# A change to a kernel

A Trainium2 kernel in raw Bass. Each change is traced through the code before it is run; then its result is given, and at the end why.

## The inputs

From the reference program:

~~~python
kernel_name = 'mk_adaln_attn_ffn_d1_seqx_r8_e214e0'
~~~

The reference program's inputs, by name, type and shape:

~~~text
x: float32 [8, 128, 512]
itok_B_0_7: int32 [8]
itok_B_0_23: int32 [8]
L0_cond_W: float32 [512, 512]
L0_cond_Wr: float32 [8, 512]
L0_cond_A: float32 [8, 16, 512]
L0_cond_B: float32 [8, 512, 16]
L0_attn_up_w: float32 [128, 512]
L0_attn_gate_w: float32 [128, 512]
L0_attn_local_point: float32 [128]
L0_attn_local_approx_output: float32 [512, 128]
L0_attn_fuse_weight: float32 [512, 128, 6]
L0_attn_discount_factor: float32 [6]
L0_attn_ffn_gate_w: float32 [1248, 512]
L0_attn_ffn_up_w: float32 [1248, 512]
L0_attn_ffn_down_w: float32 [512, 1248]
L0_cond2_W: float32 [512, 512]
L0_cond2_b: float32 [512]
L0_cond2_lora_As: float32 [32, 512, 16]
L0_cond2_lora_Bs: float32 [32, 16, 512]
L0_ffn_w1: float32 [1376, 512]
L0_ffn_w3: float32 [1376, 512]
L0_ffn_w2: float32 [512, 1376]
L0_ffn_lora_A1: float32 [16, 512]
L0_ffn_lora_B1: float32 [1376, 16]
L0_ffn_lora_A3: float32 [16, 512]
L0_ffn_lora_B3: float32 [1376, 16]
L0_ffn_lora_A2: float32 [16, 1376]
L0_ffn_lora_B2: float32 [512, 16]
~~~

## The kernel

This version passes the check below. Parts that the changes do not touch are left out, as marked.

~~~python
from contextlib import ExitStack
import concourse.bass as bass
from concourse import mybir
ALU = mybir.AluOpType
ACT = mybir.ActivationFunctionType
AX = mybir.AxisListType
F32 = mybir.dt.float32
F32R = mybir.dt.float32r
I32 = mybir.dt.int32
BF16 = mybir.dt.bfloat16
P = 128
BATCH, SEQ, D = 8, 128, 512
TOKENS = BATCH * SEQ
HALVES = 2
N = TOKENS // HALVES
TILES = N // P
KC = D // P
EXPERTS, RANK = 8, 16
SLOTS = 32
ORDERS = 6
# ... lines 21 to 23 left out
SCALING = 2.0
# ... lines 25 to 36 left out
LO_A = slice(64, 96)
LO_B = slice(32, 64)
SU_LOADS = 6
S2_B = 3 * D
KB = TILES * RANK
TOP, BOTTOM = slice(0, KB), slice(KB, 2 * KB)
S_WR = 0
S_LP = S_WR + KC * EXPERTS
S_B2 = S_LP + 1
S_DISC = S_B2 + KC
S_REV = S_DISC + ORDERS
S_IOTA = S_REV + EXPERTS
S_MASK = S_IOTA + EXPERTS
S_ID = S_MASK + TILES
S_COLS = S_ID + P
FIRST = ([("x", 0, 0), ("w", 0, 0)] + [("x", 0, c) for c in range(1, KC)]
# ... lines 53 to 59 stand in the diff
F2 = 14
LAST, END = F2 - 1, len(BLOCKS) - 1
CHUNKS = (C1, 11)
TAIL = (8, 10)
POS = {(s, c): q for q, (s, kind, c) in enumerate(BLOCKS) if kind == "u"}
SLOT = [p % RING for p in range(P_FFN)]
P_ONE, P_TWO, BLOCK_PIECES = {}, {}, []
for _q in range(F2):
    for _n in range(2):
        (P_ONE, P_TWO)[_n][_q] = len(SLOT)
        BLOCK_PIECES.append((_n, _q))
        SLOT.append(((0, 1), (3, 2))[_q % 2][_n])
# ... lines 72 to 79 left out
P_END = len(SLOT)
# ... lines 81 to 83 left out
PART1 = (slice(0, 256), slice(1536, 1792))
PART2 = (slice(256, 1792), slice(0, 1536))
RAW1 = (slice(0, 256), slice(3840, 4096))
RAW2 = (slice(512, 2048), slice(2048, 3584))
# ... lines 88 to 111 left out
for _what in [("block", _q) for _q in range(F2, END + 1)] + [("piece", 0)]:
    MERGE[_what] = len(MERGE)
MERGED = {("block", F2): 1, ("block", F2 + 1): 2, ("piece", 0): 3}
SHORT_A, SHORT_B, SHORT_C, SHORT_E, SHORT_D = (2, 0), (3, 1), (7, 6), (4, 6), (5, 7)
# ... lines 116 to 119 left out
def build(nc, x, ids_b, slot_ids, small, pieces, parts, lora_a, lora_b, stk_up, out):
    with ExitStack() as ctx:
# ... lines 122 to 126 left out
        SLOT_BYTES = 2 * N * 4
        HT_AT, G_AT = AT, AT + 14 * SLOT_BYTES
        sb("arena", [P, 28 * SLOT_BYTES // 4])
        delta = sb("delta", [P, 2 * N])
        DELTA_AT = AT + 28 * SLOT_BYTES
        HT = nc.alloc_sbuf_tensor_at("HT", [P, 7, 2, 2, N], F32R, offset=HT_AT)
        G = nc.alloc_sbuf_tensor_at("G", [P, 14, 2, N], F32R, offset=G_AT)
        HF = nc.alloc_sbuf_tensor_at("HF", [P, HALVES, KC, N], F32, offset=HT_AT + T2 * 2 * SLOT_BYTES)
        HF2 = [nc.alloc_sbuf_tensor_at(f"HF2{g}", [P, 2, N], F32, offset=G_AT + g * SLOT_BYTES) for g in (5, 7, 9, 8)]
        X = sb("X", [P, HALVES, KC, N])
        WU = sb("WU", [P, 2, 2, PLANE], F32R)
        DW = G[:, 12:14]
        raw = sb("raw", [P, 8, N])
        T = sb("T", [P, 8, N])
# ... lines 141 to 143 left out
        SU = sb("SU", [KS, 4 * P], F32R)
        su_raw = sb("su_raw", [KS, 4 * P])
        WR = sb("WR", [P, KC, 2, EXPERTS], F32R)
# ... lines 147 to 163 left out
        PS = ctx.enter_context(nc.psum_tensor("PS", [P, 8, N], F32))
        PB = [PS[:, i, :] for i in range(8)]
        raw_flat = raw[:].rearrange("p a n -> p (a n)")
        wu_flat = WU[:].rearrange("p a b n -> p (a b n)")
        def wu_at(k):
            return wu_flat[:, k:k + 2 * N].rearrange("p (b n) -> p b n", b=2)
        XS = [[HT[:, T2 + k // 2, k % 2] for k in range(KC)], [G[:, KC + k] for k in range(KC)]]
        CW = [G[:, k] for k in range(KC)]
        CA, CB, UPW, GATEW = G[:, 8], G[:, 9], DW[:, 0], DW[:, 1]
        GATED = [G[:, 10], G[:, 11]]
        APW = [wu_at(2 * N * m) for m in range(ORDERS + 1)]
        TERM = [[G[:, 2 * m + h] for m in range(ORDERS + 1)] for h in range(HALVES)]
        H = [[HT[:, (B11, B21)[c // 2], c % 2] for c in range(KC)], [HT[:, (B12, B22)[c // 2], c % 2] for c in range(KC)]]
# ... lines 177 to 182 left out
        LT = T[0:2 * EXPERTS, 6:8, :]
        HFQ = [{B11: HF[:, 0, 0:2], B21: HF[:, 0, 2:4], B12: HF[:, 1, 0:2], B22: HF[:, 1, 2:4]},
               {B11: HF2[0][:], B21: HF2[1][:], B12: HF2[2][:], B22: HF2[3][:]}]
        LOGITS, LOWB, GATEST = (0, 2), (1, 6), (2, 0)
        LOGITST = LOGITS[0]
        BASE1 = ((3, 7, 4, 5), (0, 1, 2, 3))
        UPB, GATEB = (4, 6), (5, 7)
        APB = ((0, 1, 2, 3), (4, 5, 6, 7))
# ... lines 191 to 212 left out
        p1_done, p2_done, p3_done, p4_done = sem("p1_done"), sem("p2_done"), sem("p3_done"), sem("p4_done")
        p5_done, p6_done, p7_done = sem("p5_done"), sem("p6_done"), sem("p7_done")
        down1_done, down2_done = sem("down1_done"), sem("down2_done")
# ... lines 216 to 218 left out
        hi_w = sem("hi_w")
# ... lines 220 to 228 left out
        copied_ab, copied_bc, copied_e = sem("copied_ab"), sem("copied_bc"), sem("copied_e")
# ... lines 230 to 256 left out
        added_b, added_d = sem("added_b"), sem("added_d")
# ... lines 258 to 260 left out
        out_a, out_b, out_c, out_d = sem("out_a"), sem("out_b"), sem("out_c"), sem("out_d")
# ... lines 262 to 265 left out
        merged = sem("merged")
        delta_out, merged_in = sem("delta_out"), sem("merged_in")
        out_ready = sem("out_ready")
# ... lines 269 to 271 left out
        def raw_slot(p):
            k = (0, 1, 6, 7, 2, 3)[SLOT[p]]
            return raw[:, k, :]
# ... lines 275 to 301 left out
        def outputs(q):
            return 4 * side(q) + number(q) + 1
        def outputs_ab(q):
            return outputs(q) - side(q)
# ... lines 306 to 317 left out
        def a_free(q):
            return (silu[0], unit(*chunk_of(q)) + 1) if is_up(q) else (out_a, outputs_ab(q))
        def b_free(q):
            return (silu[1], unit(*chunk_of(q)) + 1) if is_up(q) else (out_b, outputs_ab(q))
        def c_free(q):
            return (g_mul[0], unit(*chunk_of(q)) + 1) if is_up(q) else (out_c, outputs(q))
# ... lines 324 to 329 left out
        def c_wait(q):
            return {0: (res_added, 2), F2: (hi_base, base2(1, 2))}.get(q) or c_free(q - 1)
        def e_wait(q):
            return {0: (res_added, 1), F2: (hi_base, base2(1, 3))}.get(q) or (copied_e, q)
# ... lines 334 to 346 left out
        def tail_g(s, c, h):
            return G[:, ((1, 7), (3, 5))[c - TAIL[s]][h]]
        def tail_w(j):
            return wu_at(2 * N * j)
        def tail_w2():
            return G[:, 3]
        block = ctx.enter_context(nc.Block())
        @block.sync
        def _(sp):
            for kind, h, c in FIRST:
                if kind == "x":
                    sp.dma_start(X[:, h, c, :], x[h, c]).then_inc(x_in[h][c], 16)
                else:
                    sp.dma_start(raw_slot(P_CW + c), pieces[P_CW + c]).then_inc(raw_in[SLOT[P_CW + c]], 16)
            for p in range(RING, PIECES):
# ... lines 362 to 367 left out
                if k == 0:
                    a11 = slice(256 * (q % 2), 256 * (q % 2) + 256)
                    sp.dma_start(raw_slot(p)[:, a11], pieces[p][:, a11]).then_inc(raw_in[SLOT[p]], 16)
                else:
                    sp.dma_start(raw_slot(p), pieces[p]).then_inc(raw_in[SLOT[p]], 16)
            for n, (h, c, cols, _) in enumerate(OUTPUTS):
                sp.wait_ge(out_ready, n + 1)
                sp.dma_start(out[h, c, :, cols], X[:, h, c, cols]).then_inc(out_done, 16)
            sp.wait_ge(out_done, 16 * len(OUTPUTS))
        @block.gpsimd
        def _(pool):
# ... lines 379 to 386 left out
            def sums_by_dma(q):
                k, n, at = q % 2, q // 2 + 1, SUM_AT[q % 2]
                pool.wait_ge(sum_in[k], 16 * n)
                pool.dma_start(raw_flat[:, at:at + 768], parts[q][:, 1024:1792], accum_op=ALU.add).then_inc(sum_two[k], 16)
# ... lines 391 to 400 left out
            def merge_by_dma(q):
# ... lines 402 to 404 left out
                pool.dma_start(merge_region(q), delta[:], accum_op=ALU.add).then_inc(merged_in, 16)
            for q in range(1, 3):
                su_load(q)
            for q in range(F2 + 2, END + 1):
# ... lines 409 to 412 left out
        def _(act):
            def copy(o, i):
                return nc.scalar.activation(o, i, ACT.Copy)
            def x_hi(h, c):
                act.wait_ge(x_in[h][c], 16)
                copy(XS[h][c][:, 0, :], X[:, h, c, :]).then_inc(hi_x, 1)
            def w_hi(p, dst):
                act.wait_ge(raw_in[SLOT[p]], raw_count(p))
                copy(dst[:, 0, :], raw_slot(p)).then_inc(hi_w, 1)
            def gate_low(h):
                act.wait_ge(low_mul, h + 1)
                copy(GATED[h][:, 0, :], T[:, 2 + h, :]).then_inc(hi_low, 1)
            def base_hi(h, c):
                act.wait_ge(base_done, KC * h + c + 1)
                hi = copy(H[h][c][:, 0, :], PB[BASE1[h][c]][:])
                if h == 0:
                    hi = copy(HF[:, 0, c, :], PB[BASE1[h][c]][:])
# ... lines 430 to 432 left out
            for kind, h, c in FIRST:
                if kind == "x":
                    x_hi(h, c)
                elif c:
                    w_hi(P_CW + c, CW[c])
                else:
                    act.wait_ge(raw_in[P_CW], raw_count(P_CW))
                    copy(CW[0][:, 0, 0:P], raw_slot(P_CW)[:, 0:P]).then_inc(hi_first, 1)
                    copy(CW[0][:, 0, P:], raw_slot(P_CW)[:, P:]).then_inc(hi_w, 1)
                    act.wait_ge(small_in, 16)
                    copy(WR[:, :, 0, :], sm[:, S_WR:S_WR + KC * EXPERTS].rearrange("p (k e) -> p k e", k=KC)).then_inc(hi_wr, 1)
# ... lines 444 to 446 left out
            for h in range(HALVES):
                act.wait_ge(logits_t_done, h + 1)
                copy(LT[:, h, :], PB[LOGITS[h]][0:2 * EXPERTS, :]).then_inc(logits_copied, 1)
            act.wait_ge(gap_done, 1)
            nc.scalar.activation(col[:, 5, :], col[:, 4, :], ACT.Exp).then_inc(exp_done, 1)
            for h in range(HALVES):
                act.wait_ge(gates_t_done, h + 1)
                copy(T[:, h, :], PB[GATEST[h]][:]).then_inc(gates_copied, 1)
# ... lines 455 to 461 left out
            for m in range(ORDERS + 1):
# ... lines 463 to 465 left out
                nc.scalar.activation(APW[m][:, 0, :], raw_slot(p), ACT.Copy, scale=scale).then_inc(hi_w, 1)
            def term_hi(h, m):
# ... lines 468 to 473 left out
                copy(TERM[h][m][:, 0, :], src).then_inc(hi_term, 1)
# ... lines 475 to 485 left out
            def t_hi(op, src, made, count):
                act.wait_ge(t_made, made)
                copy(HT[:, op, :, 0, :], src).then_inc(hi_t, 1)
            def part1_hi(q, free=None, n=0):
# ... lines 490 to 494 left out
                elif q < F2 + 2:
                    act.wait_ge(merged, MERGED["block", q])
                else:
                    act.wait_ge(merged_in, 16 * merged_by_dma(q))
                copy(WU[:, w_set(q), 0, PART1[k]], raw_flat[:, RAW1[k]]).then_inc(hi_w, 1)
            def part2_hi(q):
# ... lines 501 to 506 left out
                copy(WU[:, w_set(q), 0, PART2[k]], raw_flat[:, RAW2[k]]).then_inc(hi_w, 1)
            def delta_hi(q):
# ... lines 509 to 514 left out
                nc.scalar.activation(delta[:], PS[:, 6:8, :].rearrange("p b n -> p (b n)"), ACT.Copy,
                                     scale=SCALING).then_inc(delta_out, 1)
            def tail_hi(j):
                if j == 0:
                    act.wait_ge(p4_done, LAST)
                p = P_TAIL + j
                act.wait_ge(raw_in[SLOT[p]], raw_count(p))
                copy(tail_w(j)[:, 0, :], raw_slot(p)).then_inc(hi_w, 1)
            def s13_hi():
                act.wait_ge(raw_in[SLOT[P_S13]], raw_count(P_S13))
                copy(S13[:], raw_slot(P_S13)[0:KS]).then_inc(hi_w, 1)
            def s2_hi(k):
                act.wait_ge(raw_in[SLOT[P_S2 + k]], raw_count(P_S2 + k))
                copy(S2[:, k * D:(k + 1) * D], raw_slot(P_S2 + k)[0:KS]).then_inc(hi_w, 1)
            def copy_ab(q):
                act.wait_ge(*b_wait(q))
                act.wait_ge(p1_done, q + 1)
                copy(bank_b(q), bank_a(q)).then_inc(copied_ab, 1)
            def copy_bc(q):
                act.wait_ge(*c_wait(q))
                act.wait_ge(p6_done, q + 1)
                copy(bank_c(q), bank_b(q)).then_inc(copied_bc, 1)
            def copy_e(q):
                if q:
                    act.wait_ge(added_d, q)
                act.wait_ge(p5_done, q + 1)
                copy(T[:, 4, :], bank_e(q)).then_inc(copied_e, 1)
# ... lines 542 to 549 left out
            def tail_g_hi(s, c, h):
                act.wait_ge(g_mul[h], unit(s, c) + 1)
                copy(tail_g(s, c, h)[:, 0, :], T[:, 2 + h, :]).then_inc(hi_g, 1)
            def t1_hi(s, c):
                act.wait_ge(g_summed, G_SUM[s, c, "T1"])
                copy(g_ops(s, c, B11, T1, 0), T[:, 2:7:4, :]).then_inc(hi_g, 1)
            def t23_hi(s, c):
                act.wait_ge(g_summed, G_SUM[s, c, "T2"])
                copy(g_ops(s, c, T2, 1, 0), T[:, 6:8, :]).then_inc(hi_g, 1)
            def b2_hi(s, c):
                for h in range(HALVES):
                    act.wait_ge(g_mul[h], unit(s, c) + 1)
                copy(g_ops(s, c, B21, 1, 0), T[:, 2:4, :]).then_inc(hi_g, 1)
            def t4_hi(s, c):
                act.wait_ge(g_summed, G_SUM[s, c, "T4"])
                copy(g_op(s, c, T4)[:, 0, :], T[:, 2, :]).then_inc(hi_g, 1)
            def steady(q):
                s, c = chunk_of(q - 1)
                up = is_up(q - 1)
                odd = up and c % 2 == 1 and c < TAIL[s]
                part1_hi(q + 1, p4_done, q)
                copy_bc(q)
                if F2 < q <= END - 2:
                    delta_hi(q + 2)
                if odd:
                    t23_hi(s, c)
                elif up and is_up(q) and c < TAIL[s]:
                    t1_hi(s, c)
                copy_e(q)
                if odd:
# ... lines 580 to 593 left out
                if odd:
# ... lines 595 to 603 left out
                s2_hi(3)
                tail_hi(0)
                block_silu(q, 0)
                tail_hi(1)
                for k in range(2):
                    w_hi(P_W2 + k, W2[k])
                block_silu(q, 1)
                for k in range(2, KC):
                    w_hi(P_W2 + k, W2[k])
                for h in range(HALVES):
                    tail_g_hi(0, C1 - 1, h)
            def end_hi():
# ... lines 616 to 628 stand in the diff
                    copy(T[:, SHORT_E[e], :], PB[4]).then_inc(copied_e, 1)
                    tail_g_hi(1, 10, e)
            def su_hi(q):
                act.wait_ge(su_in, 16 * (q + 1))
                if q:
                    act.wait_ge(merge_done, MERGE["block", POS[1, 2 * q - 1]] + 1)
                copy(SU[:], su_raw[:]).then_inc(hi_su, 1)
            act.wait_ge(upgate_done, 4)
            t_hi(T1, HFQ[0][B11], 1, 1)
            t_hi(T4, HFQ[0][B21], 4, 2)
            act.wait_ge(t_ready, 2)
            t_hi(T2, HFQ[0][B22], 4, 3)
# ... lines 641 to 655 left out
            def x1_hi(h):
                for c in range(KC):
                    act.wait_ge(x1_done, KC * h + c + 1)
                    copy(XS2[h][c][:, 0, :], X[:, h, c, :]).then_inc(hi_x1, 1)
            act.wait_ge(lora_a_in, 16 * BATCH)
            for h in range(HALVES):
                copy(a2_part(h, 0), a2_raw(h)).then_inc(hi_lora, 1)
# ... lines 663 to 665 left out
            copy(B2S[:, :, 0, :], gb_raw).then_inc(hi_lora, 1)
            copy(B2S[TOP, :, 1, :], gb_raw[TOP]).then_inc(hi_lora, 1)
            su_hi(0)
            def low_hi(h):
                act.wait_ge(low_mul, HALVES + h + 1)
                copy(MASKED[h][:, 0, :], T[:, h, :]).then_inc(hi_low, 1)
                copy(MASKED[h][BOTTOM, 1, :], T[TOP, h, :]).then_inc(stacked_low, 1)
# ... lines 673 to 676 left out
            def quad_hi(op, n):
                act.wait_ge(hi_base, n)
                copy(HT[:, op, :, 0, :], HFQ[1][op]).then_inc(hi_quad, 1)
            def quad_half_hi(op, k, n):
                act.wait_ge(hi_base, n)
                copy(HT[:, op, k, 0, :], HFQ[1][op][:, k, :]).then_inc(hi_quad, 1)
            def t_half_hi(op, k, src, n):
                act.wait_ge(t_made, n)
                copy(HT[:, op, k, 0, :], src).then_inc(hi_t, 1)
# ... lines 686 to 717 left out
            for q in range(F2 + 1, END):
# ... lines 719 to 721 left out
        def _(dve):
# ... lines 723 to 728 left out
            def lo(dst, full, hi):
                return V.tensor_tensor(dst, full, f32(hi), ALU.subtract)
            def x_lo(h, c):
                dve.wait_ge(hi_x, KC * h + c + 1)
                lo(XS[h][c][:, 1, :], X[:, h, c, :], XS[h][c][:, 0, :]).then_inc(x_ready, 1)
            def w_lo(p, dst):
                dve.wait_ge(hi_w, p + 1)
                lo(dst[:, 1, :], raw_slot(p), dst[:, 0, :]).then_inc(w_ready, 1)
# ... lines 737 to 742 left out
            def first_max(logits, m, k, one):
                step(V.tensor_reduce(col[:, m, :], logits, AX.X, ALU.max))
                step(V.tensor_tensor(eq[:, 0], logits, over_e(col[:, m, :]), ALU.is_equal))
                step(V.tensor_tensor(eq[:, 1], eq[:, 0], rev, ALU.mult))
                step(V.tensor_reduce(col[:, k, :], eq[:, 1], AX.X, ALU.max))
                step(V.tensor_tensor(one, rev, over_e(col[:, k, :]), ALU.is_equal))
            def route():
                dve.wait_ge(logits_done, 1)
                ps = PB[LOGITST][:, 0:BATCH * 2 * EXPERTS].rearrange("p (t a e) -> p t a e", t=BATCH, a=2)
                step(V.scalar_tensor_tensor(lg2[:], lang[:], LANG_BIAS, ps[:, :, 0, :], ALU.mult, ALU.add))
                V.tensor_tensor(lg[:], ps[:, :, 1, :], lg2[:], ALU.add).then_inc(logits_read, 1)
                dve.wait_ge(logits_read, 1)
                first_max(lg[:], 0, 1, one1[:])
                step(V.scalar_tensor_tensor(lg2[:], one1[:], -BIG, lg[:], ALU.mult, ALU.add))
                first_max(lg2[:], 2, 3, one2[:])
                V.tensor_tensor(col[:, 4, :], col[:, 2, :], col[:, 0, :], ALU.subtract).then_inc(gap_done, 1)
            def gates():
                dve.wait_ge(exp_done, 1)
                step(V.tensor_scalar(col[:, 6, :], col[:, 5, :], 1.0, 1.0 / SCALING, ALU.add, ALU.mult))
                step(V.reciprocal(col[:, 6, :], col[:, 6, :]))
                step(V.tensor_tensor(col[:, 7, :], col[:, 5, :], col[:, 6, :], ALU.mult))
                step(V.tensor_tensor(one1[:], one1[:], over_e(col[:, 6, :]), ALU.mult))
                step(V.tensor_tensor(one2[:], one2[:], over_e(col[:, 7, :]), ALU.mult))
                step(V.tensor_tensor(one1[:], one1[:], one2[:], ALU.add))
# ... lines 767 to 770 left out
            def gate_low(h):
                dve.wait_ge(low_done, h + 1)
                dve.wait_ge(gates_copied, h + 1)
                V.tensor_tensor(T[:, 2 + h, :], PB[LOWB[h]][:], T[:, h, :], ALU.mult).then_inc(low_mul, 1)
# ... lines 775 to 780 left out
            for kind, h, c in FIRST:
                if kind == "x":
                    x_lo(h, c)
                elif c:
                    w_lo(P_CW + c, CW[c])
                else:
                    dve.wait_ge(hi_first, 1)
                    lo(CW[0][:, 1, 0:P], raw_slot(P_CW)[:, 0:P], CW[0][:, 0, 0:P]).then_inc(first_ready, 1)
                    dve.wait_ge(hi_w, 1)
                    lo(CW[0][:, 1, P:], raw_slot(P_CW)[:, P:], CW[0][:, 0, P:]).then_inc(w_ready, 1)
# ... lines 791 to 798 left out
            w_lo(P_CA, CA)
            w_lo(P_CB, CB)
# ... lines 801 to 808 left out
            step(V.tensor_scalar(slot_f[:, 1, :], slot_f[:, 0, :], 0.0, float(SLOTS), ALU.is_lt, ALU.mult))
            step(V.tensor_tensor(slot_f[:, 2, :], slot_f[:, 0, :], slot_f[:, 1, :], ALU.add))
            V.tensor_scalar(slot_ok[:], slot_f[:, 2, :], 0.0, SLOTS - 1.0, ALU.max, ALU.min).then_inc(slots_ok, 1)
            w_lo(P_UP, UPW)
            w_lo(P_GATE, GATEW)
            dve.wait_ge(coef_done, 1)
            for m in range(ORDERS + 1):
                p = P_AP + m
                dve.wait_ge(hi_w, p + 1)
                if m == 0:
                    lo(APW[m][:, 1, :], raw_slot(p), APW[m][:, 0, :]).then_inc(w_ready, 1)
                else:
                    V.scalar_tensor_tensor(APW[m][:, 1, :], raw_slot(p), coef[:, m - 1:m], f32(APW[m][:, 0, :]),
                                           ALU.mult, ALU.subtract).then_inc(w_ready, 1)
            def term(h, m):
# ... lines 824 to 829 left out
                V.tensor_tensor(q, a, b, ALU.mult).then_inc(term_mul, 1)
# ... lines 831 to 834 left out
            for h in range(HALVES):
# ... lines 836 to 840 left out
                V.tensor_scalar(T[:, h, :], PB[GATEB[h]][:], small_col(S_LP), None, ALU.subtract).then_inc(delta_done, 1)
# ... lines 842 to 844 left out
                V.scalar_tensor_tensor(T[:, 2 + h, :], T[:, 2 + h, :], THD, T[:, h, :], ALU.is_le,
                                       ALU.mult).then_inc(delta_done, 1)
# ... lines 847 to 854 left out
            def t_add(dst, a, b):
                V.tensor_tensor(dst, a, b, ALU.subtract).then_inc(t_made, 1)
            def t_neg(dst, a, b):
                V.scalar_tensor_tensor(dst, a, -1.0, b, ALU.mult, ALU.subtract).then_inc(t_made, 1)
# ... lines 859 to 861 left out
            def part1_lo(q):
                dve.wait_ge(hi_w, P_ONE[q] + 1)
                k, w = q % 2, WU[:, w_set(q)]
                lo(w[:, 1, PART1[k]], raw_flat[:, RAW1[k]], w[:, 0, PART1[k]]).then_inc(w_ready, 1)
            def part2_lo(q):
                dve.wait_ge(hi_w, P_TWO[q] + 1)
                k, w = q % 2, WU[:, w_set(q)]
                lo(w[:, 1, PART2[k]], raw_flat[:, RAW2[k]], w[:, 0, PART2[k]]).then_inc(w_ready, 1)
# ... lines 870 to 875 left out
            def sums(q):
                if q < F2:
# ... lines 878 to 881 left out
                    V.tensor_tensor(two, two, three, ALU.add).then_inc(sums_in, 1)
                    return
                if q < F2 + 2:
                    dve.wait_ge(merged, MERGED["block", q])
# ... lines 886 to 889 left out
                V.tensor_tensor(sum_at(q, "S1"), raws(q, "A21"), raws(q, "A22"), ALU.add).then_inc(dve_step, 1)
                V.tensor_tensor(sum_at(q, "S3"), raws(q, "A11"), raws(q, "A21"), ALU.add).then_inc(dve_step, 1)
                dve.wait_ge(dve_step, n + 1)
                V.tensor_tensor(sum_at(q, "S2"), sum_at(q, "S1"), raws(q, "A11"), ALU.add).then_inc(dve_step, 1)
                dve.wait_ge(dve_step, n + 3)
                V.tensor_tensor(sum_at(q, "S4"), raws(q, "A12"), sum_at(q, "S2"), ALU.add).then_inc(sums_done, 1)
                steps[0] = n + 3
            def tail_lo(j):
                w_lo(P_TAIL + j, tail_w(j))
            def add_b(q):
                dve.wait_ge(copied_bc, q + 1)
                dve.wait_ge(copied_e, q + 1)
                V.tensor_tensor(bank_b(q), bank_b(q), T[:, 4, :], ALU.add).then_inc(added_b, 1)
            def add_d(q):
                dve.wait_ge(p7_done, q + 1)
                V.tensor_tensor(T[:, 5, :], bank_c(q), T[:, 4, :], ALU.add).then_inc(added_d, 1)
            def g_home(s, c, h):
                return T[:, 7 if h and c < TAIL[s] and c % 2 == 0 else 2 + h, :]
            def mul0(s, c):
                q = POS[s, c]
                dve.wait_ge(p4_done, q + 1)
# ... lines 911 to 913 left out
                V.scalar_tensor_tensor(T[:, 2, :], bank_c(q), -1.0, T[:, 0, :], ALU.mult, ALU.mult).then_inc(g_mul[0], 1)
            def mul1(s, c):
                dve.wait_ge(added_d, POS[s, c] + 1)
# ... lines 917 to 919 left out
                V.scalar_tensor_tensor(g_home(s, c, 1), T[:, 5, :], -1.0, T[:, 1, :], ALU.mult, ALU.mult).then_inc(g_mul[1], 1)
            def t1_sum(s, c):
                dve.wait_ge(g_mul[0], unit(s, c) + 1)
                dve.wait_ge(g_mul[1], unit(s, c) + 1)
                V.tensor_tensor(T[:, 6, :], T[:, 2, :], T[:, 7, :], ALU.subtract).then_inc(g_summed, 1)
            def t23_sums(s, c):
                dve.wait_ge(g_mul[1], unit(s, c) + 1)
                dve.wait_ge(g_ready, G_SPLIT[s, c - 1, "T1"])
                V.scalar_tensor_tensor(T[:, 6, :], T[:, 6, :], -1.0, T[:, 3, :], ALU.mult, ALU.subtract)
                V.tensor_tensor(T[:, 7, :], T[:, 3, :], T[:, 7, :], ALU.subtract).then_inc(g_summed, 1)
            def t4_sum(s, c):
                dve.wait_ge(g_ready, G_SPLIT[s, c, "B21"])
                V.scalar_tensor_tensor(T[:, 2, :], T[:, 6, :], -1.0, T[:, 2, :], ALU.mult, ALU.subtract).then_inc(g_summed, 1)
            def tail_g_lo(s, c, h):
                dve.wait_ge(hi_g, G_SPLIT[s, c, h])
                lo(tail_g(s, c, h)[:, 1, :], T[:, 2 + h, :], tail_g(s, c, h)[:, 0, :]).then_inc(g_ready, 1)
# ... lines 936 to 944 left out
            def t4_lo(s, c):
                dve.wait_ge(hi_g, G_SPLIT[s, c, "T4"])
                lo(g_op(s, c, T4)[:, 1, :], T[:, 2, :], g_op(s, c, T4)[:, 0, :]).then_inc(g_ready, 1)
            def x_out(q, name):
                k = number(q)
                c1, c2 = 2 * (k % 2) + q % 2, 2 * (k % 2) + 1 - q % 2
                h, c, src, done, out_n, op = {
                    "a": (0, c1, bank_a(q), p2_done, out_a, ALU.add),
                    "b": (1, c1, bank_b(q), p3_done, out_b, ALU.add),
                    "c": (0, c2, bank_c(q), p4_done, out_c, ALU.subtract),
                    "d": (1, c2, T[:, 5, :], added_d, out_d, ALU.subtract)}[name]
                dve.wait_ge(done, q + 1)
                V.tensor_tensor(X[:, h, c, :], X[:, h, c, :], src, op).then_inc(out_n, 1)
            def steady(q):
                s, c = chunk_of(q - 1)
                up = is_up(q - 1)
                odd = up and c % 2 == 1 and c < TAIL[s]
                if not up:
                    x_out(q - 1, "c")
                else:
                    mul0(s, c)
                    if odd:
                        t23_sums(s, c)
                    elif c < TAIL[s]:
                        t1_sum(s, c)
                sums(q + 1)
                part1_lo(q + 1)
                if odd:
                    t23_lo(s, c)
                elif up and is_up(q) and c < TAIL[s]:
                    t1_lo(s, c)
                add_b(q)
# ... lines 977 to 988 stand in the diff
                        for h in range(HALVES):
                            tail_g_lo(*held, h)
                    else:
                        t1_lo(*held)
                if is_up(q):
                    mul1(s, number(q))
                else:
                    if q != LAST - 1:
                        x_out(q, "a")
                    x_out(q, "d")
                    if q == LAST - 1:
# ... lines 1000 to 1004 left out
            def last(q):
# ... lines 1006 to 1013 left out
                for k in range(2):
                    w_lo(P_W2 + k, W2[k])
                mul1(0, C1 - 1)
                mul0(0, C1 - 1)
                w_lo(P_W2 + 2, W2[2])
                for h in range(HALVES):
                    tail_g_lo(0, C1 - 1, h)
                w_lo(P_W2 + 3, W2[3])
            def s13_lo():
                dve.wait_ge(hi_w, P_S13 + 1)
                V.tensor_tensor(S13[LO_A], raw_slot(P_S13)[LO_A], f32(S13[LO_A]), ALU.subtract).then_inc(w_ready, 1)
            def s2_lo(k):
                dve.wait_ge(hi_w, P_S2 + k + 1)
                rows, cols = LO_A if k < 3 else LO_B, slice(k * D, (k + 1) * D)
                V.tensor_tensor(S2[rows, cols], raw_slot(P_S2 + k)[rows], f32(S2[rows, cols]), ALU.subtract).then_inc(w_ready, 1)
            def su_lo(q):
                dve.wait_ge(hi_su, q + 1)
                V.tensor_tensor(SU[LO_B], su_raw[LO_B], f32(SU[LO_B]), ALU.subtract).then_inc(su_ready, 1)
            def merge_block(q):
                for p in (P_ONE[q], P_TWO[q]):
                    dve.wait_ge(raw_in[SLOT[p]], raw_count(p))
                dve.wait_ge(merge_done, MERGE["block", q] + 1)
                update = PS[:, 6:8, :].rearrange("p b n -> p (b n)")
                V.scalar_tensor_tensor(merge_region(q), update, SCALING, merge_region(q), ALU.mult, ALU.add).then_inc(merged, 1)
# ... lines 1038 to 1044 stand in the diff
                V.tensor_tensor(PB[SHORT_B[e]], PB[SHORT_B[e]], T[:, SHORT_E[e], :], ALU.add).then_inc(added_b, 1)
# ... lines 1046 to 1055 stand in the diff
            steps[0] += 2
            q1 = HFQ[0]
            dve.wait_ge(dve_step, steps[0])
            t_add(q1[B11], q1[B11], q1[B12])
            t_add(T[:, 6:8, :], q1[B22], q1[B12])
            dve.wait_ge(t_made, 1)
            t_neg(q1[B22], q1[B11], q1[B22])
            dve.wait_ge(t_made, 3)
            t_neg(q1[B21], q1[B22], q1[B21])
            t_lo(T1, q1[B11], 1)
            dve.wait_ge(t_made, 4)
            t_lo(T4, q1[B21], 2)
# ... lines 1068 to 1071 left out
            part2_lo(0)
            for h in range(HALVES):
                for c in range(KC):
                    dve.wait_ge(approx_done, KC * h + c + 1)
                    V.tensor_tensor(X[:, h, c, :], PB[APB[h][c]][:], X[:, h, c, :], ALU.add).then_inc(res_added, 1)
# ... lines 1077 to 1080 left out
            part2_lo(1)
# ... lines 1082 to 1085 left out
            def x1_add(h, c):
                dve.wait_ge(down1_done, KC * h + c + 1)
                V.tensor_tensor(X[:, h, c, :], PB[DOWNB[h][c]][:], X[:, h, c, :], ALU.add).then_inc(x1_done, 1)
            def x1_lo(h, c):
                dve.wait_ge(hi_x1, KC * h + c + 1)
                lo(XS2[h][c][:, 1, :], X[:, h, c, :], XS2[h][c][:, 0, :]).then_inc(x1_ready, 1)
# ... lines 1092 to 1105 left out
            def mask_low(h):
                dve.wait_ge(low_done, HALVES + h + 1)
                mask = sm[:, S_MASK:S_MASK + TILES].unsqueeze(2).to_broadcast([P, TILES, P])
                V.scalar_tensor_tensor(T[:, h, :].rearrange("p (t n) -> p t n", t=TILES),
                                       PB[LOW2B[h]][:].rearrange("p (t n) -> p t n", t=TILES), SCALING, mask,
                                       ALU.mult, ALU.mult).then_inc(low_mul, 1)
# ... lines 1112 to 1129 left out
            part2_lo(F2)
# ... lines 1131 to 1135 left out
            part2_lo(F2 + 1)
# ... lines 1137 to 1149 left out
            quad_half_lo(B22, 0, 3)
            t_half_lo(T2, 0, T[:, 6, :], 6)
            t_sums(1)
            t_half_lo(T3, 0, q2[B12][:, 0, :], 7)
            t_half_lo(T2, 1, T[:, 7, :], 8)
            t4_half_sum(1)
            t_half_lo(T3, 1, q2[B12][:, 1, :], 9)
            quad_half_lo(B22, 1, 4)
            t_lo(T4, q2[B21], 10)
            add_b(F2)
            add_d(F2)
            mul1(1, 0)
# ... lines 1162 to 1185 stand in the diff
                pe.matmul(o, w[:, 1, cols], xx[:, 0, :], start=start, stop=False)
                pe.matmul(o, w[:, 0, cols], xx[:, 1, :], start=False, stop=False)
                return pe.matmul(o, w[:, 0, cols], xx[:, 0, :], start=False, stop=stop)
            def more_product(o, w, xx, cols, stop):
                pe.matmul(o, w[:, 1, cols], xx[:, 0, :], start=False, stop=False, skip_group_check=True)
                pe.matmul(o, w[:, 0, cols], xx[:, 1, :], start=False, stop=False, skip_group_check=True)
                return pe.matmul(o, w[:, 0, cols], xx[:, 0, :], start=False, stop=stop, skip_group_check=True)
            def chunk(k):
                return slice(k * P, (k + 1) * P)
            def logits(h, k):
                bank, xk = PB[LOGITS[h]], XS[h][k]
                if k:
                    pe.matmul(bank[0:EXPERTS, :], WR[:, k, 0, :], xk[:, 1, :], start=False, stop=False,
                              skip_group_check=True)
                mm = pe.matmul(bank[0:2 * EXPERTS, :], WR[:, k, :, :].rearrange("p a e -> p (a e)"), xk[:, 0, :],
# ... lines 1201 to 1204 left out
                if k == KC - 1:
                    mm.then_inc(logits_t_done, 1)
            def transpose_logits():
                for h in range(HALVES):
                    pe.wait_ge(logits_copied, HALVES)
                    for t in range(TILES):
                        a = (TILES * h + t) * 2 * EXPERTS
                        mm = pe.transpose(PB[LOGITST][:, a:a + 2 * EXPERTS], LT[:, h, chunk(t)],
                                          sm[0:2 * EXPERTS, S_ID:S_ID + 2 * EXPERTS])
                mm.then_inc(logits_done, 1)
            def low_rank(h, w, bank, ready, count, between=None):
                for k in range(KC):
# ... lines 1217 to 1219 left out
                    mm = product(PB[bank][:], w, XS[h][k], chunk(k), k == 0, k == KC - 1)
                mm.then_inc(low_done, 1)
            def base(xs, banks, ws, p0, frees):
                for k in range(KC):
                    pe.wait_ge(w_ready, p0 + k + 1)
                    for o in range(KC):
                        if k == 0 and frees[o] is not None:
                            pe.wait_ge(*frees[o])
                        product(PB[banks[o]][:], ws[k], xs[k], chunk(o), k == 0, False)
            def add_low(h, banks, w, low, n):
                pe.wait_ge(low_ready, n)
                for o in range(KC):
                    product(PB[banks[o]][:], w, low, chunk(o), False, True).then_inc(base_done, 1)
            def transpose_gates(h):
                pe.wait_ge(gates_done, h + 1)
                for t in range(TILES):
                    mm = pe.transpose(PB[GATEST[h]][:, chunk(t)], T[:, 4 + h, chunk(t)], sm[:, S_ID:S_ID + P])
                mm.then_inc(gates_t_done, 1)
# ... lines 1238 to 1240 left out
            def first_product():
# ... lines 1242 to 1244 left out
                pe.matmul(bank, CW[0][:, 0, chunk(0)], XS[0][0][:, 0, :], start=True, stop=False)
                pe.wait_ge(x_ready, 1)
                pe.matmul(bank, CW[0][:, 0, chunk(0)], XS[0][0][:, 1, :], start=False, stop=False)
                pe.wait_ge(first_ready, 1)
                pe.matmul(bank, CW[0][:, 1, chunk(0)], XS[0][0][:, 0, :], start=False, stop=False)
            def base_0(k, between=None):
# ... lines 1251 to 1253 left out
                for o in range(KC):
# ... lines 1255 to 1261 left out
                    product(PB[BASE1[0][o]], CW[k], XS[0][k], chunk(o), k == 0, False)
# ... lines 1263 to 1284 left out
            for h in range(HALVES):
                for k in range(2):
                    pe.wait_ge(w_ready, (P_UP, P_GATE)[k] + 1)
                    pe.wait_ge(*frees[2 * h + k])
                    for c in range(KC):
                        pe.wait_ge(base_ready, KC * h + c + 1)
                        mm = product(PB[(UPB, GATEB)[k][h]][:], (UPW, GATEW)[k], H[h][c], chunk(c), c == 0, c == KC - 1)
                    mm.then_inc(upgate_done, 1)
                if h == 0:
                    add_low(1, BASE1[1], CB, GATED[1], 2)
            for m, h in [(0, 0), (1, 0), (0, 1), (1, 1)] + [(m, h) for m in range(2, ORDERS + 1) for h in range(HALVES)]:
                pe.wait_ge(w_ready, P_AP + m + 1)
                pe.wait_ge(term_ready, split_count(h, m))
                for o in range(KC):
# ... lines 1299 to 1303 left out
                    mm = product(PB[APB[h][o]][:], APW[m], TERM[h][m], chunk(o), m == 0, m == ORDERS)
                    if m == ORDERS:
                        mm.then_inc(approx_done, 1)
                if m < 4 and h == 1:
                    mm.then_inc(order_done, 1)
            def seven(w, weight, k, moving, bank, start):
                at = OPERAND[weight][k]
                for kc in range(2):
                    cols, (hi, low) = slice(at + kc * P, at + (kc + 1) * P), moving(kc)
                    pe.matmul(bank, w[:, 1, cols], hi, start=start and kc == 0, stop=False, skip_group_check=not start)
                    pe.matmul(bank, w[:, 0, cols], low, start=False, stop=False, skip_group_check=not start)
                    mm = pe.matmul(bank, w[:, 0, cols], hi, start=False, stop=kc == 1, skip_group_check=not start)
                return mm
# ... lines 1317 to 1360 left out
            def p4(q):
                pe.wait_ge(added_d, q + 1)
                operand_ready(q, "p4", "T4")
                product_of(q, "A22", T4, bank_c(q), False).then_inc(p4_done, 1)
            def short(e, weight, op, bank, start):
                at = OPERAND[weight][END % 2] + e * P
                w, cols, hi, low = WU[:, w_set(END)], slice(at, at + P), G[:, 2 * op, 0, :], G[:, 2 * op, 1, :]
                pe.matmul(bank, w[:, 1, cols], hi, start=start, stop=False, skip_group_check=not start)
                pe.matmul(bank, w[:, 0, cols], low, start=False, stop=False, skip_group_check=not start)
                return pe.matmul(bank, w[:, 0, cols], hi, start=False, stop=True, skip_group_check=not start)
            def short_1(e):
                pe.wait_ge(w_ready, P_ONE[END] + 1)
                pe.wait_ge(*a_free(END - 2 + e))
                pe.wait_ge(g_ready, G_SPLIT[1, 8, "T1"])
                short(e, "A11", B11, PB[SHORT_A[e]], True).then_inc(p1_done, 1)
            def short_6(e):
                pe.wait_ge(w_ready, P_TWO[END] + 1)
                pe.wait_ge(copied_ab, END + e + 1)
                pe.wait_ge(g_ready, G_SPLIT[1, 9, "T2"])
                short(e, "S2", T2, PB[SHORT_B[e]], False).then_inc(p6_done, 1)
            def short_5(e):
                pe.wait_ge(copied_e, END + e)
# ... lines 1383 to 1386 left out
            def short_7(e):
                pe.wait_ge(copied_bc, END + e + 1)
                short(e, "S3", T3, PB[SHORT_C[e]], False).then_inc(p7_done, 1)
            def short_3(e):
                pe.wait_ge(added_b, END + e + 1)
                short(e, "S4", B22, PB[SHORT_B[e]], False).then_inc(p3_done, 1)
            def short_4(e):
                pe.wait_ge(added_d, END + e + 1)
                pe.wait_ge(g_ready, G_SPLIT[1, 9, "T4"])
                short(e, "A22", T4, PB[SHORT_C[e]], False).then_inc(p4_done, 1)
            def block(q):
                p6(q)
                if F2 < q <= END - 2:
                    merge_block(q + 2)
                if q == END - 1:
                    banks_free(("piece", 0))
                    pe.matmul(PB[6], S2[:, chunk(10)], S2[:, S2_B:S2_B + D], start=True, stop=True).then_inc(merge_done, 1)
                if q != F2 + 1:
                    p5(q)
# ... lines 1406 to 1416 stand in the diff
                pe.wait_ge(w_ready, P_TAIL + j + 1)
                pe.wait_ge(g_ready, G_SPLIT[0, c, h])
                for o in range(KC):
                    bank = PB[DOWNB[h][o]]
                    if j == 0 and TAIL_FREE[h][o]:
                        pe.wait_ge(*TAIL_FREE[h][o])
                    if o == 2:
                        mm = more_product(bank, tail_w(j), tail_g(0, c, h), chunk(o), c == C1 - 1)
                    else:
                        mm = product(bank, tail_w(j), tail_g(0, c, h), chunk(o), j == 0, c == C1 - 1)
                    if c == C1 - 1:
                        mm.then_inc(down1_done, 1)
            TAIL_FREE = ((None, None, None, a_free(LAST)), (b_free(LAST), (copied_e, LAST + 1), None, c_free(LAST)))
            def banks_free(what):
                n = MERGE[what]
                if n:
                    prior = [w for w in MERGE if MERGE[w] < n][-1]
                    if prior in MERGED:
                        pe.wait_ge(merged, MERGED[prior])
                    else:
                        pe.wait_ge(delta_out, merged_by_dma(prior[1]))
            def merge_up(c, odd):
                pe.wait_ge(su_ready, c // 2 + 1)
                for d in range(KC):
                    bank = PB[6 + (1 - d // 2 if odd else d // 2)].rearrange("p (k a n) -> p a k n", k=2, a=2)[:, d % 2]
                    mm = pe.matmul(bank, S13[:, chunk(d)], SU[:, c % 2 * 2 * P:(c % 2 + 1) * 2 * P], start=True, stop=True)
                mm.then_inc(merge_done, 1)
            def merge_down(n, odd):
                for j in range(4):
                    bank = PB[6 + (1 - j % 2 if odd else j % 2)].rearrange("p (o j n) -> p j o n", o=2, j=2)[:, j // 2]
                    o = S2_B + (1 - n % 2) * 2 * P
                    mm = pe.matmul(bank, S2[:, chunk(4 * (n // 2) + j)], S2[:, o:o + 2 * P], start=True, stop=True)
                mm.then_inc(merge_done, 1)
            def merge_short():
                for j in range(2):
                    mm = pe.matmul(PB[7 - j], S2[:, chunk(8 + j)], S2[:, S2_B:S2_B + D], start=True, stop=True)
                mm.then_inc(merge_done, 1)
            def merge_block(q):
                banks_free(("block", q))
                if q == END:
# ... lines 1457 to 1472 left out
            def low_rank2(h):
                bank = PB[LOW2B[h]]
                pe.wait_ge(lora_ready, h + 1)
                for k in range(KC):
                    pe.wait_ge(x1_ready, x_count(h, k))
                    both = A2S[:, h, chunk(k)]
# ... lines 1479 to 1481 left out
                    mm = pe.matmul(bank[:], both, XS2[h][k][:, 0, :], start=(k == 0), stop=(k == KC - 1))
# ... lines 1483 to 1485 left out
                mm.then_inc(low_done, 1)
            def base2_chunk(h, o, free, n):
                pe.wait_ge(free, n)
                for k in range(KC):
                    pe.wait_ge(w_ready, P_W2 + k + 1)
                    product(PB[BASE2[h][o]][:], W2[k], XS2[h][k], chunk(o), k == 0, False)
            def add_low2(h, o):
# ... lines 1493 to 1495 left out
                pe.matmul(bank, B2S[:, h, 1, chunk(o)], MASKED[h][:, 1, :], start=False, stop=False)
                pe.matmul(bank, B2S[:, h, 0, chunk(o)], MASKED[h][:, 0, :], start=False, stop=True).then_inc(base_done, 1)
# ... lines 1498 to 1532 left out
            pe.wait_ge(w_ready, P_S2 + 4)
            for q in range(F2 + 1, END):
                block(q)
            for e in range(2):
                short_6(e)
            short_5(0)
            for e in range(2):
                short_2(e)
            short_5(1)
            for e in range(2):
                short_7(e)
            for e in range(2):
# ... lines 1545 to 1559 stand in the diff
    import concourse.bacc as bacc
    from concourse.bass_utils import run_bass_kernel_spmd
    a = {k: np.asarray(v) for k, v in inputs.items()}
    def by_chunk(w):
        return w.T.reshape(-1, P, w.shape[0]).transpose(1, 0, 2)
    def padded(w, rows):
        return np.concatenate([w, np.zeros((rows - w.shape[0],) + w.shape[1:], w.dtype)])
    def wide(w):
        return np.concatenate([w, np.zeros((w.shape[0], D - w.shape[1]), w.dtype)], axis=1)
    xs = a["x"].reshape(HALVES, N, KC, P).transpose(0, 2, 3, 1)
    pieces = list(by_chunk(a["L0_cond_W"]).transpose(1, 0, 2))
    pieces.append(by_chunk(a["L0_cond_A"].reshape(EXPERTS * RANK, D)).reshape(P, D))
# ... lines 1572 to 1576 left out
    def ffn(gate, up, down, chunks):
        g, u = (by_chunk(padded(w, chunks * P)).reshape(P, KC, chunks, P) for w in (gate, up))
        down = padded(down.T, chunks * P).reshape(chunks, P, D)
        def up_piece(c, k, odd):
            pair = [w[:, 2 * k:2 * k + 2, c].reshape(P, D // 2) for w in (g, u)]
            return np.concatenate(pair[::-1] if odd else pair, axis=1)
# ... lines 1583 to 1602 left out
    def second_ffn():
        up_piece, down = ffn(a["L0_ffn_w1"], a["L0_ffn_w3"], a["L0_ffn_w2"], C2)
        return [piece for q in range(F2, len(BLOCKS)) for piece in block_pieces(up_piece, down, q)] + [np.roll(w, D // 2, axis=1) for w in down[TAIL[1]:]]
# ... lines 1606 to 1628 left out
        np.eye(P, dtype=np.float32),
# ... lines 1630 to 1647 left out
    args.append(nc.dram_tensor("out_x", (HALVES, KC, P, N), F32, kind="ExternalOutput").ap())
# ... lines 1649 to 1651 left out
~~~

## The check

Each version is built for the chip and then run in the instruction-level simulator with its race detector on. The run must end, and the outputs must be finite and agree with the reference within bounds. A version can fail by a data race, a semaphore race, a deadlock, NaN or inf, wrong values, a read of memory that it has not written, or a refusal by the build. The simulator fills memory that was never written with NaN and refuses most reads of bytes that still belong to an earlier tile.

## Change 1, to the kernel above

~~~diff
--- before.py
+++ after.py
@@ -53,7 +53,7 @@
          + [("w", 0, 1), ("x", 1, 0), ("x", 1, 1), ("w", 0, 2), ("x", 1, 2), ("x", 1, 3), ("w", 0, 3)])
 OUTPUTS = [(0, 0, slice(0, N), 2), (1, 0, slice(0, N), 3), (0, 1, slice(0, N), 0), (1, 1, slice(0, N), 1),
            (1, 2, slice(0, N), 5), (1, 3, slice(0, N), 4), (0, 2, slice(0, N), 7),
-           (0, 3, slice(0, N // 2), 6), (0, 3, slice(N // 2, N), 2)]
+           (0, 3, slice(0, N // 2), 6), (0, 3, slice(N // 2, N), 6)]
 BLOCKS = [(s,) + b for s in range(2)
           for b in [("u", 0), ("u", 1), ("u", 2), ("u", 3), ("u", 4), ("d", 0), ("d", 1),
                     ("u", 5), ("u", 6), ("u", 7), ("u", 8), ("d", 2), ("d", 3), ("u", 9)] + [("u", 10), ("e", 0)] * s]
@@ -616,13 +616,11 @@
                 act.wait_ge(silu[1], unit(1, 10) + 1)
                 act.wait_ge(p1_done, END + 2)
                 copy(PB[SHORT_B[1]], PB[SHORT_A[1]]).then_inc(copied_ab, 1)
+                act.wait_ge(merged, MERGED["piece", 0])
+                copy(tail_w2()[:, 0, :], raw_slot(P_END)).then_inc(hi_w, 1)
                 for e in range(2):
                     act.wait_ge(p6_done, END + e + 1)
-                    if e:
-                        act.wait_ge(merged, MERGED["piece", 0])
                     copy(PB[SHORT_C[e]], PB[SHORT_B[e]]).then_inc(copied_bc, 1)
-                act.wait_ge(merged, MERGED["piece", 0])
-                copy(tail_w2()[:, 0, :], raw_slot(P_END)).then_inc(hi_w, 1)
                 for e in range(2):
                     act.wait_ge(*((g_ready, G_SPLIT[1, 9, "T4"]) if e else (added_d, END)))
                     act.wait_ge(p5_done, END + e + 1)
@@ -977,12 +975,16 @@
                 if odd:
                     b2_lo(s, c)
                 add_d(q)
-                part2_lo(q + 1)
                 if q == END - 1:
+                    t4_sum(s, c)
                     merge_piece()
-                if odd:
-                    t4_sum(s, c)
+                    part2_lo(q + 1)
                     t4_lo(s, c)
+                else:
+                    part2_lo(q + 1)
+                    if odd:
+                        t4_sum(s, c)
+                        t4_lo(s, c)
                 if second_down(q):
                     held = chunk_of(q - 2)
                     if held[1] == TAIL[s]:
@@ -1038,7 +1040,11 @@
             def merge_piece():
                 dve.wait_ge(raw_in[SLOT[P_END]], raw_count(P_END))
                 dve.wait_ge(merge_done, MERGE["piece", 0] + 1)
-                V.scalar_tensor_tensor(raw_slot(P_END), PB[6], SCALING, raw_slot(P_END), ALU.mult, ALU.add).then_inc(merged, 1)
+                for k in range(2):
+                    cols = slice(k * 2 * P, (k + 1) * 2 * P)
+                    mm = V.scalar_tensor_tensor(raw_slot(P_END)[:, cols], PB[6][:, cols], (-SCALING, SCALING)[k],
+                                                raw_slot(P_END)[:, cols], ALU.mult, (ALU.subtract, ALU.add)[k])
+                mm.then_inc(merged, 1)
             def short_add_b(e):
                 dve.wait_ge(copied_bc, END + e + 1)
                 dve.wait_ge(copied_e, END + e + 1)
@@ -1046,10 +1052,8 @@
             def short_add_d(e):
                 dve.wait_ge(p7_done, END + e + 1)
                 V.tensor_tensor(T[:, SHORT_D[e], :], PB[SHORT_C[e]], T[:, SHORT_E[e], :], ALU.add).then_inc(added_d, 1)
-            def short_out(e, h):
-                dve.wait_ge(*((added_d, END + e + 1) if h else (p4_done, END + e + 1)))
-                V.tensor_tensor(X[:, h, 2 + e, :], X[:, h, 2 + e, :], T[:, SHORT_D[e], :] if h else PB[SHORT_C[e]],
-                                ALU.subtract).then_inc((out_c, out_d)[h], 1)
+            def short_out_d(e):
+                V.tensor_tensor(X[:, 1, 2 + e, :], X[:, 1, 2 + e, :], T[:, SHORT_D[e], :], ALU.subtract).then_inc(out_d, 1)
             for k in range(2):
                 V.tensor_tensor(HF[:, 1, 2 * k:2 * k + 2, :], f32(HT[:, (B12, B22)[k], :, 0, :]),
                                 f32(HT[:, (B12, B22)[k], :, 1, :]), ALU.add).then_inc(dve_step, 1)
@@ -1162,24 +1166,28 @@
             for q in range(F2 + 1, END):
                 steady(q)
             mul0(1, 10)
+            w_lo(P_END, tail_w2())
+            short_add_b(0)
+            tail_g_lo(1, 10, 0)
+            short_add_b(1)
             for e in range(2):
-                short_add_b(e)
-            short_add_d(0)
-            tail_g_lo(1, 10, 0)
-            short_add_d(1)
+                short_add_d(e)
             tail_g_lo(1, 10, 1)
-            w_lo(P_END, tail_w2())
             for e in range(2):
-                short_out(e, 1)
-            for e in range(2):
-                short_out(e, 0)
+                dve.wait_ge(added_d, END + e + 1)
+                short_out_d(e)
             for n, (h, c, cols, bank) in enumerate(OUTPUTS):
                 if c == 1:
                     dve.wait_ge((out_a, out_b)[h], outputs_ab(END - 4))
+                elif c == 0:
+                    dve.wait_ge((out_c, out_d)[h], outputs(END - 4))
+                elif h:
+                    dve.wait_ge(out_d, outputs(END - 3) + c - 1)
                 else:
-                    dve.wait_ge((out_c, out_d)[h], outputs(END - 4 if c == 0 else END - 3) + (c - 1 if c else 0))
+                    dve.wait_ge(*((out_a, outputs_ab(END - 3)) if c == 2 else (out_c, outputs(END - 3))))
                 dve.wait_ge(down2_done, n + 1)
-                V.tensor_tensor(X[:, h, c, cols], PB[bank][:, cols], X[:, h, c, cols], ALU.add).then_inc(out_ready, 1)
+                V.tensor_tensor(X[:, h, c, cols], X[:, h, c, cols], PB[bank][:, cols],
+                                ALU.add if c < 2 else ALU.subtract).then_inc(out_ready, 1)
         @block.tensor
         def _(pe):
             def product(o, w, xx, cols, start, stop):
@@ -1406,11 +1414,12 @@
                 p2(q)
                 p7(q)
                 if q == END - 1:
-                    for e in range(2):
-                        short_1(e)
+                    short_1(0)
                 elif q != LAST:
                     p1(q + 1)
                 p3(q)
+                if q == END - 1:
+                    short_1(1)
                 p4(q)
             def tail(h, j):
                 c = TAIL[0] + j
@@ -1545,15 +1554,14 @@
                 short_3(e)
             for e in range(2):
                 short_4(e)
-            last_free = [None] * KC + [c_free(END - 1), (copied_e, END + 2), (out_c, 9), (out_c, 10), (out_ready, 1)]
             pe.wait_ge(w_ready, P_END + 1)
             for n, (h, o, cols, bank) in enumerate(OUTPUTS):
                 pe.wait_ge(g_ready, G_SPLIT[1, 10, h])
-                if n < KC:
-                    mm = more_product(PB[bank], tail_w2(), tail_g(1, 10, h), chunk((o + 2) % KC), True)
+                if h == 0 or o < 2:
+                    mm = more_product(PB[bank][:, cols], tail_w2(), tail_g(1, 10, h)[:, :, cols], chunk((o + 2) % KC), True)
                 else:
-                    pe.wait_ge(*last_free[n])
-                    mm = product(PB[bank][:, cols], tail_w2(), tail_g(1, 10, h)[:, :, cols], chunk((o + 2) % KC), True, True)
+                    pe.wait_ge(*(c_free(END - 1) if o == 2 else (copied_e, END + 2)))
+                    mm = product(PB[bank], tail_w2(), tail_g(1, 10, h), chunk((o + 2) % KC), True, True)
                 mm.then_inc(down2_done, 1)
 def kernel(**inputs):
     import numpy as np
~~~

### Trace

1. The hunks, in order.
- `OUTPUTS`: entry 8 moves from bank 2 to bank 6.
- `end_hi`: the `tail_w2()` hi copy (`G[:, 3]`, `hi_w`) and its `merged` wait move ahead of the `copied_bc` loop.
- DVE `steady(END-1)`: order becomes `t4_sum`, `merge_piece`, `part2_lo`, `t4_lo`.
- `merge_piece`: two halves of `raw_slot(P_END)` from `PB[6]`; half 0 is negated; one `merged` increment.
- `short_out` becomes `short_out_d`; the h=0 subtraction and `out_c` 9, 10 go.
- DVE ending: `w_lo(P_END)` earlier, new waits, subtract for c ≥ 2.
- PE `block`: `short_1(1)` moves behind `p3(q)`.
- PE ending: `last_free` goes; outputs 6, 7, 8 accumulate in banks 7, 6, 6.

2. Constants. `BLOCKS` has 14 + 16 entries, so END = 29, LAST = 13. The down blocks of side 1 are q = 19, 20, 25, 26. Block 27 is u9, block 28 is u10. `outputs(26)` = 4+3+1 = 8, and `outputs_ab(26)` = 7, matching the skipped "a" at LAST-1. The old waits `(out_c, 9)`, `(out_c, 10)` are 8+1 and 8+2, which agrees. In `steady(28)` the chunk of block 27 is (1, 9). `TAIL[1]` = 10, so `odd` is true and the unconditional `t4_sum`/`t4_lo` equal the old calls.

3. Does the sign come out? Old: X[0,2+e] = X − C_e + W·g. New: X − (C_e − W·g), which needs negated weights for outputs o = 2, 3. These use `chunk((o + 2) % KC)` = chunks 0, 1 = columns 0:256. Half k=0 computes (PB6·(−2)) − raw = −(raw + 2·PB6) on columns 0:256, which is the negated merged weight. Half k=1 gives raw + 2·PB6 on 256:512, which serves o = 0, 1 with `ALU.add`. For h=1, o = 2, 3, a fresh product gives −W·g, and the subtraction restores +W·g. The arithmetic is consistent.

4. One increment on two halves. The halves touch disjoint columns of `raw`. `merged` rides on the second instruction. The Trainium skill (PSUM — Partial Sum Buffer) states that the VectorE queue is strict FIFO and that an engine-attached update fires on completion. The DVE reader `w_lo(P_END)` also waits `hi_w`, which follows ACT's `merged` wait. `MERGED["piece", 0]` = 3 is still the third increment.

5. Can ACT overwrite `G[:, 3]` while PE still reads it? `short` reads `G[:, 2 * op]`, only even slots. `tail_g(1, 10, h)` is `G[:, 1]` and `G[:, 7]`. The copy now stands behind `act.wait_ge(p1_done, END + 2)`, the increment of `short_1(1)`. That product now follows `p3(28)`, and matmuls complete in program order. Only `p4(28)` is left of block 28, and the loss of the `p6_done` waits matters only if it reads slot 3. Its operand mapping is left out, and block 28 is an up block. DVE's lo write into `G[:, 3]` waits `hi_w` ≥ P_END+1.

6. `hi_w` and `w_ready` counts. On ACT the copy crosses only `copied_bc` copies, so its `hi_w` index is unchanged. On DVE, `part2_lo(29)` in `steady(28)` still precedes `w_lo(P_END)`, so `w_ready` keeps its order.

7. Is there a wait cycle? `merge_piece` needs `merge_done`, raised at the head of `block(28)` after `banks_free`, and the raw load. `t4_sum` needs `g_ready` from `b2_lo`, just above it. ACT's tail copy needs `merged` 3 (DVE, `steady(28)`) and `p1_done` 31. `short_1(1)` needs `a_free(28)` = `silu[0]`, which comes before `end_hi`, and `p3(28)` needs `added_b` 29 from `steady(28)`. `w_lo(P_END)` then needs only that copy. `short_add_b(0)` needs `copied_bc` 30 and `copied_e` 30. These come from `short_6` and `short_5(0)`, which need `w_ready` for `part2_lo(29)`, already issued. `tail_g_lo(1, 10, 0)` needs `tail_g_hi(1, 10, 0)`, right after the e=0 copy and `g_mul[0]`. `short_add_b(1)` needs `copied_e` 31, that is `t4_lo` and `short_5(1)`, which waits `copied_e` 30. Part of `short_5` is left out; the printed edges close no cycle.

8. The removed `merged` wait before the copy into `PB[SHORT_C[1]]` = bank 6. `merge_piece` reads bank 6, and ACT now waits `merged` 3 before the whole loop, so the write stays behind both reads.

9. T reorderings. `t4_sum` writes `T[:, 2]` and reads `T[:, 6]`, and it waits `g_ready` for "B21". ACT overwrites `T[:, 6]` only after `g_ready` for "T4". `short_add_d(0)` writes `T[:, 5]` after `p7_done` 30, as before. `short_add_d(1)` writes `T[:, 7]`. `tail_g_lo` uses `T[:, 2 + h]`, disjoint from both.

10. Banks 7 and 6 as accumulators. `short_7(e)` and `short_4(e)` write `PB[SHORT_C[e]]` = 7, 6 with `start=False`, so the written bits are set over all 512 columns. Outputs 6, 7, 8 add with `start=False`. The last reader before them is `short_add_d(e)`, and `short_4(e)` waits `added_d` END+e+1, so PE's later writes are behind it. Fresh products 4, 5 use banks 5 and 4 with the old waits `c_free(28)` and `(copied_e, 31)`.

11. X ordering. Output 6 writes X[0,2]. Block 26 has k=3, q%2=0, so c1 = 2 ("a", `out_a` 7) and c2 = 3 ("c", `out_c` 8). The new waits name exactly these. Block 25 wrote the swapped pair earlier; `down2_done` also lies behind many later DVE increments. For h=1, `out_d` 9 and 10 come from `short_out_d(0)`, `(1)`.

12. Outputs 7 and 8 share bank 6. PE: n=7 writes `PB[6][:, 0:256]` and raises `down2_done` to 8. For n=8 the only wait is `pe.wait_ge(g_ready, G_SPLIT[1, 10, h])`, long satisfied, and three matmuls write `PB[6][:, 256:512]`. DVE at n=7: `dve.wait_ge(down2_done, n + 1)` = 8, then it reads `PB[6][:, 0:256]`. Does anything keep that read apart from the n=8 writes? The read waits for 8, not 9. PE has no wait on `out_ready`; `(out_ready, 1)` left with `last_free`, and it guarded bank 2. The old code put the second half in another bank. The Trainium skill (PSUM — Partial Sum Buffer) states that two engines on one bank and quadrant collide even at disjoint columns. Both accesses cover all 128 partitions. The read becomes ready at the instant the n=8 matmuls start, and no line orders them in either direction.

13. Weighing. Signs, counts and written bits hold, and no cycle shows. The `G[:, 3]` move rests partly on omitted lines and shows no fault. The unordered DVE read and TensorE write in bank 6 stand on every schedule, though the bytes are disjoint, so the values may still be right. The result depends on whether the detector checks by bank. The forecast is a PSUM bank conflict at outputs 7 and 8.

Verdict before the run: it fails with a data race (chance of passing: 35 in 100).

### Result

The version failed with a data race.

~~~text
PsumBankConflict: PSUM bank conflict (core 0): DVE READ(PS) and the earlier PE WRITE(PS) both use PSUM bank 6, partitions 0-31, and nothing orders them: the earlier instruction is PE instruction #1957 and engine DVE is only synchronized with PE instructions through #1954.
Prior Instruction I-5343 :  PE Matmult out=[dt.float32@PS_set+3328:[[4096, 128], [1, 256]]] in=[dt.float32r@G_50_set+1280:[[14336, 128], [1, 256]], dt.float32r@G_50_set+3200:[[14336, 128], [1, 128]]] start_tensor_calc=False stop_tensor_calc=True tile_size=(128, 128) tile_position=(0, 0)  update:S[down2_done]++1
Current Instruction I-2745 : DVE TensorTensor wait:S[down2_done]>=8 out=[dt.float32@X_set+1536:[[4096, 128], [1, 256]]] in=[dt.float32@X_set+1536:[[4096, 128], [1, 256]], dt.float32@PS_set+3072:[[4096, 128], [1, 256]]] op=AluOpType.subtract  update:S[out_ready]++1
~~~

## Trying a fix

Step 12 names this fault. `I-5343` is the last matmul of output 8, into bank 6 from column 256 (3328); `I-2745` reads output 7 from 3072 after `down2_done` 8, hence only through PE #1954. Waiting for 9 puts both reads behind both writes.

~~~diff
--- before.py
+++ after.py
@@ -1186,5 +1186,5 @@
                 else:
                     dve.wait_ge(*((out_a, outputs_ab(END - 3)) if c == 2 else (out_c, outputs(END - 3))))
-                dve.wait_ge(down2_done, n + 1)
+                dve.wait_ge(down2_done, n + 1 + (n == len(OUTPUTS) - 2))
                 V.tensor_tensor(X[:, h, c, cols], X[:, h, c, cols], PB[bank][:, cols],
                                 ALU.add if c < 2 else ALU.subtract).then_inc(out_ready, 1)
~~~

Only n = 7 changes, from 8 to 9, the total of `down2_done`. TensorE raises all nine without waiting on `out_ready`, so no cycle arises. Banks of outputs 0 to 6 are distinct, so the slip has no second place. Accumulating in bank 6 and the sign change stay. The message came near the program's end, leaving few accesses unchecked; the numerical comparison, not reached before, is the main remaining risk. Chance of passing: 89 in 100.

The patched version passed the check.

The run confirms that raising the n = 7 wait to 9 clears the bank 6 conflict and that values and counts pass; no chip ran the patched version. The patch cures the fault, since both reads of bank 6 now follow both writes. It gives up the overlap of the first half's subtraction with the n = 8 matmuls. A TensorE wait on `out_ready` of 8 before n = 8 would be another place. The change's other hunks passed only together.

## Why change 1 failed

The rule that decides the case comes from the Trainium skill (PSUM — Partial Sum Buffer): two engines on one bank and quadrant collide even at disjoint columns.

Before the change the second half stood in bank 2, so its matmuls did not touch the bank that DVE was reading for the first half. The wait `(out_ready, 1)` kept them behind the earlier read of bank 2.

By the same page, a chip raises `PSUM_COLLISION` on such an overlap and the reader mostly gets wrong data (not run).

The trace in hindsight. Step 12 decided it. One sentence of step 11 is false: block 25 did not write the swapped pair of chunks 2 and 3. It is `("d", 2)`, so k = 2 and q % 2 = 1 give c1 = 1 and c2 = 0, the chunks whose outputs wait on the counts of `END - 4`. The slip has no bearing on the fault.

The doubt in step 13 is settled, because the check goes by bank and partitions. The patched version keeps the moved `G[:, 3]` copy and the negated half, so steps 3 to 5 and 7 hold in the simulator. The trace named no second fault, and the run showed none.

Several steps rested on left-out lines. Step 2 relied on `side`, `number` and `chunk_of`. Step 5 relied on the operands of `p4`, `short_5` and `short_2`, of which it flagged only `p4`. Step 7 relied on `short_5` and the place of `end_hi`, and step 11 relied on `number`.

To carry over. When a change moves a column-split output into one PSUM bank, check that the reader of the first half waits for the last matmul into that bank, or that the next matmuls into it wait for that reader, or that the halves sit in different banks. Disjoint columns of one bank and quadrant do not keep two engines apart.
